# A change to a kernel

A Trainium2 kernel in Tile for eight cores. Each change is traced through the code before it is run; then its result is given, and at the end why.

## The reference

~~~python
import numpy as np
import jax
import jax.numpy as jnp
def _softmax(x, axis=-1):
    return jax.nn.softmax(x, axis=axis)
def _gelu(x):
    return jax.nn.gelu(x, approximate=True)
def _silu(x):
    return jax.nn.silu(x)
def _sigmoid(x):
    return jax.nn.sigmoid(x)
def _layernorm(x, axis=-1, eps=1e-05):
    m = jnp.mean(x, axis=axis, keepdims=True)
    v = jnp.var(x, axis=axis, keepdims=True)
    return (x - m) / jnp.sqrt(v + eps)
def _scatter_add(tgt, idx, src, axis=0):
    return tgt.at[idx].add(src)
def _segment_sum(src, seg, n):
    return jax.ops.segment_sum(src, seg, n)
kernel_name = 'mk_xattn_ffn_d1_seqx_r4_246e97'
def setup_float32(seed: int=0):
    np.random.seed(seed)
    _w = jnp.asarray
    def _rec_inputs():
        import jax
        import jax.numpy as jnp
        _rk = jax.random.key(0)
        x = -0.0003929 + 0.9999 * jax.random.normal(jax.random.fold_in(_rk, 1), (2, 1024, 256), jnp.float32)
        _lenS = 1024 - jax.random.randint(jax.random.fold_in(_rk, 7), (2,), 0, max(1, 1024 // 4) + 1, jnp.int32)
        _lenS2 = 77 - jax.random.randint(jax.random.fold_in(_rk, 8), (2,), 0, max(1, 77 // 4) + 1, jnp.int32)
        _ctx_1024P = jax.random.normal(jax.random.fold_in(_rk, 11), (2, 16, 256), jnp.float32)
        _ctx_1024c = jax.random.dirichlet(jax.random.fold_in(_rk, 511), 0.3 * jnp.ones((16,), jnp.float32), (2, 77))
        _ctx_1024t = jnp.einsum('bsk,bkd->bsd', _ctx_1024c, _ctx_1024P)
        _ctx_1024t = _ctx_1024t * jax.lax.rsqrt(jnp.mean(jnp.square(_ctx_1024t)) + 1e-12) * 0.953939
        ctx_1024 = 2.81802e-05 + 1.00001 * (_ctx_1024t + 0.3 * jax.random.normal(jax.random.fold_in(_rk, 611), (2, 77, 256), jnp.float32))
        return (x, ctx_1024)
    x, ctx_1024 = _rec_inputs()
    def _L0_xattn_setup():
        import jax, jax.numpy as jnp
        import numpy as np
        B, LQ, LKV, D = (8, 512, 512, 256)
        key = jax.random.key(0)
        k1, k2, k3, k4, k5, k6, k7 = jax.random.split(key, 7)
        s = 1.0 / np.sqrt(D)
        return {'query': jax.random.normal(k1, (B, LQ, D), jnp.float32), 'key': jax.random.normal(k2, (B, LKV, D), jnp.float32), 'value': jax.random.normal(k3, (B, LKV, D), jnp.float32), 'Wq': jax.random.uniform(k4, (D, D), jnp.float32, -s, s), 'bq': jax.random.uniform(k5, (D,), jnp.float32, -s, s), 'Wk': jax.random.uniform(k6, (D, D), jnp.float32, -s, s), 'bk': jax.random.uniform(k7, (D,), jnp.float32, -s, s), 'scale_factor': 32, 'dropout_p': 0}
    _L0_xattn_all = _L0_xattn_setup()
    _L0_xattn_in = {k: v for k, v in _L0_xattn_all.items() if k in ('Wq', 'bq', 'Wk', 'bk')}
    del _L0_xattn_all
    def _L0_ffn_setup():
        import jax, jax.numpy as jnp
        import numpy as np
        B, S, D, E, F = (2, 512, 256, 8, 1024)
        key = jax.random.key(0)
        ks = jax.random.split(key, 4)
        return {'hidden_states': jax.random.normal(ks[0], (B, S, D), dtype=jnp.float32), 'Wr': jax.random.normal(ks[1], (D, E), dtype=jnp.float32) * (1.0 / np.sqrt(D)), 'W1': jax.random.normal(ks[2], (E, D, F), dtype=jnp.float32) * (1.0 / np.sqrt(D)), 'b1': jnp.zeros((E, F), dtype=jnp.float32), 'W2': jax.random.normal(ks[3], (E, F, D), dtype=jnp.float32) * (1.0 / np.sqrt(F)), 'b2': jnp.zeros((E, D), dtype=jnp.float32)}
    _L0_ffn_all = _L0_ffn_setup()
    _L0_ffn_in = {k: v for k, v in _L0_ffn_all.items() if k in ('Wr', 'W1', 'b1', 'W2', 'b2')}
    del _L0_ffn_all
    return {'x': x, 'ctx_1024': ctx_1024, 'L0_xattn_Wq': _L0_xattn_in['Wq'], 'L0_xattn_bq': _L0_xattn_in['bq'], 'L0_xattn_Wk': _L0_xattn_in['Wk'], 'L0_xattn_bk': _L0_xattn_in['bk'], 'L0_ffn_Wr': _L0_ffn_in['Wr'], 'L0_ffn_W1': _L0_ffn_in['W1'], 'L0_ffn_b1': _L0_ffn_in['b1'], 'L0_ffn_W2': _L0_ffn_in['W2'], 'L0_ffn_b2': _L0_ffn_in['b2']}
def reference_float32(x, ctx_1024, L0_xattn_Wq, L0_xattn_bq, L0_xattn_Wk, L0_xattn_bk, L0_ffn_Wr, L0_ffn_W1, L0_ffn_b1, L0_ffn_W2, L0_ffn_b2):
    import jax
    import jax.numpy as jnp
    def _L0_xattn_ref(query, key, value, Wq, bq, Wk, bk, scale_factor, dropout_p):
        import jax, jax.numpy as jnp
        import numpy as np
        B, LQ, LKV, D = (8, 512, 512, 256)
        q = jnp.einsum('bld,ed->ble', query, Wq) + bq
        k = jnp.einsum('bld,ed->ble', key, Wk) + bk
        scores = jnp.einsum('bqd,bkd->bqk', q, k) / jnp.float32(scale_factor)
        attn = jax.nn.softmax(scores, axis=-1)
        return jnp.einsum('bqk,bkd->bqd', attn, value)
    def _L0_ffn_ref(hidden_states, Wr, W1, b1, W2, b2):
        import jax, jax.numpy as jnp
        import numpy as np
        B, S, D, E, F = (2, 512, 256, 8, 1024)
        b, s, d = hidden_states.shape
        e = Wr.shape[1]
        x = hidden_states.reshape(b * s, d)
        router_logits = x @ Wr
        router_probs = jax.nn.softmax(router_logits, axis=-1)
        expert_idx = jnp.argmax(router_probs, axis=-1)
        p_max = jnp.max(router_probs, axis=-1, keepdims=True)
        def expert_mlp(w1, bb1, w2, bb2):
            h = jax.nn.gelu(x @ w1 + bb1, approximate=False)
            return h @ w2 + bb2
        outs = jax.vmap(expert_mlp)(W1, b1, W2, b2)
        onehot = jax.nn.one_hot(expert_idx, e, dtype=x.dtype)
        next_states = jnp.einsum('te,etd->td', onehot, outs)
        out = p_max * next_states
        return out.reshape(b, s, d)
    x = x + _L0_xattn_ref(_layernorm(x, axis=-1), ctx_1024, ctx_1024, L0_xattn_Wq, L0_xattn_bq, L0_xattn_Wk, L0_xattn_bk, 32, 0)
    x = x + _L0_ffn_ref(_layernorm(x, axis=-1), L0_ffn_Wr, L0_ffn_W1, L0_ffn_b1, L0_ffn_W2, L0_ffn_b2)
    return x
_drawn_inputs = setup_float32
def setup_float32(seed=0):
    import zlib
    import numpy as np
    out = dict(_drawn_inputs(seed))
    spreads = {'L0_ffn_b1': (0.0, 0.352), 'L0_ffn_b2': (0.0, 0.1)}
    factors = {'L0_xattn_bq': 7.953, 'L0_xattn_bk': 8.0}
    for name, (base, spread) in spreads.items():
        noise = np.random.default_rng([zlib.crc32(name.encode()), seed]).standard_normal(out[name].shape)
        drawn = base * np.exp(spread * noise) if base else spread * noise
        out[name] = jnp.asarray(drawn.astype(out[name].dtype))
    for name, factor in factors.items():
        out[name] = (out[name] * factor).astype(out[name].dtype)
    return out
def setup_inputs():
    return {k: jnp.asarray(v).astype(jnp.bfloat16) for k, v in setup_float32(0).items()}
def reference(**inputs):
    out = reference_float32(**{k: v.astype(jnp.float32) for k, v in inputs.items()})
    return jax.tree.map(lambda v: v.astype(jnp.bfloat16), out)
~~~

## The kernel

This version passes the check below.

~~~python
from concourse import mybir
import concourse.bass as bass
from concourse.libnrt import PhysicalAddress, logical_to_physical_core_id
from concourse.replica_groups import get_dma_mask_from_physical
BF = mybir.dt.bfloat16
F32 = mybir.dt.float32
I16 = mybir.dt.int16
I32 = mybir.dt.int32
U32 = mybir.dt.uint32
PE_, ACT_, DVE_ = mybir.EngineType.PE, mybir.EngineType.Activation, mybir.EngineType.DVE
ALU = mybir.AluOpType
ACTF = mybir.ActivationFunctionType
AX = mybir.AxisListType
NC8 = ("core_a", "core_b", "hbm")
L = 77
C = 96
E = 8
def input_shard_spec():
    return {"x": (None, NC8, None)}
def kernel(tc, ins, outs):
    nc = tc.nc
    x, ctx = ins["x"], ins["ctx_1024"]
    Wq, bq, Wk, bk = (ins["L0_xattn_" + n] for n in ("Wq", "bq", "Wk", "bk"))
    Wr, W1, b1, W2, b2 = (ins["L0_ffn_" + n] for n in ("Wr", "W1", "b1", "W2", "b2"))
    out = outs[0]
    V, S, G, T = nc.vector, nc.scalar, nc.gpsimd, nc.tensor
    groups = [list(range(8))]
    with (
        tc.sbuf_pool(name="sb", bufs=1) as sb,
        tc.psum_pool(name="psy", bufs=1) as psy,
        tc.psum_pool(name="ps", bufs=6) as ps,
    ):
        cnt = [0]
        def sbt(shape, dt, name):
            return sb.tile(shape, dt, name=name)
        def pst(shape, dt=F32):
            cnt[0] += 1
            return ps.tile(shape, dt, tag="ps", name=f"ps{cnt[0]}")
        def scopy(o, i):
            S.activation(o, i, ACTF.Copy)
        ms = tc.manual_schedule()
        ms.__enter__()
        xt = sbt([128, 2, 256], BF, "xt")
        ct = sbt([L, 2, 256], BF, "ct")
        wq = sbt([128, 2, 256], BF, "wq")
        wk = sbt([128, 2, 256], BF, "wk")
        wr = sbt([128, 2, 8], BF, "wr")
        rqk = sbt([4, 128], BF, "rqk")
        rb1 = sbt([64, 128], BF, "rb1")
        o3 = sbt([C + 8, 256], BF, "o3")
        w1 = sbt([128, E, 2, 1024], BF, "w1")
        w2 = sbt([128, E, 8, 256], BF, "w2")
        S.preload_act_table_set("natural_log_exp_and_others")
        nc.sync.dma_start(out=xt[:], in_=x.rearrange("b t d -> t b d"))
        nc.scalar.dma_start(out=wk[:], in_=Wk.rearrange("(k p) d -> p k d", p=128))
        nc.sync.dma_start(out=wq[:], in_=Wq.rearrange("(k p) d -> p k d", p=128))
        nc.scalar.dma_start(out=ct[:], in_=ctx.rearrange("b t d -> t b d"))
        nc.sync.dma_start(out=rqk[0:2, :], in_=bq.rearrange("(k p) -> k p", p=128))
        nc.scalar.dma_start(out=rqk[2:4, :], in_=bk.rearrange("(k p) -> k p", p=128))
        def load_w1(e):
            nc.sync.dma_start(out=w1[:, e], in_=W1[e].rearrange("(k p) f -> p k f", p=128))
        def load_w2(e, cuts=(0, 8)):
            for f0, f1 in zip(cuts[:-1], cuts[1:]):
                f = slice(f0, f1)
                nc.sync.dma_start(out=w2[:, e, f], in_=W2[e].rearrange("(k p) d -> p k d", p=128)[:, f])
        for e in range(E - 2):
            load_w1(e)
            load_w2(e)
            if e == 1:
                nc.sync.dma_start(out=o3[C:C + 8, :], in_=b2[:, :])
        load_w1(E - 2)
        load_w1(E - 1)
        load_w2(E - 2, (0, 4, 8))
        load_w2(E - 1, (0, 4, 6, 8))
        pid = nc.partition_id([mybir.EngineType.SP, ACT_])
        ident = sbt([128, 128], BF, "ident")
        ones = sbt([128, 128], BF, "ones")
        zeros = sbt([128, 128], BF, "zeros")
        pw = sbt([128, 2], F32, "pw")
        mean_w = sbt([128, 128], BF, "mean_w")
        eights = sbt([128, 128], BF, "eights")
        w8f = sbt([128, 8], F32, "w8f")
        w8r = sbt([1, 8], BF, "w8r")
        upper8 = sbt([128, 128], BF, "upper8")
        slot = sbt([128, E, C], I16, "slot")
        NCH = 7
        chn = [128, 128, 128, C, C, C, C]
        slotc = sbt([128, NCH], F32, "slotc")
        wrc = sbt([128, 2, 8], F32, "wrc")
        wrh = sbt([128, 2, 2, 9], BF, "wrh")
        V.memset(ones[:], 1.0)
        V.memset(zeros[:], 0.0)
        V.memset(pw[:], 1e-5)
        V.memset(mean_w[:], 1.0 / 256)
        V.memset(eights[:], 8.0)
        V.memset(wrh[:, 0, :, 8:9], -1.0 / 256)
        V.memset(wrh[:, 1, :, 8:9], 0.0)
        G.affine_select(out=ident[:], in_=ones[:], compare_op=ALU.is_equal, fill=0.0,
                        base=0, pattern=[[-1, 128]], channel_multiplier=1)
        nc.gpsimd.dma_start(out=wr[:], in_=Wr.rearrange("(k p) e -> p k e", p=128))
        nc.gpsimd.dma_start(out=rb1[:], in_=b1.rearrange("e (k p) -> (e k) p", p=128))
        G.iota(w8f[:], pattern=[[-1, 8]], base=8, channel_multiplier=0,
               allow_small_or_imprecise_dtypes=True)
        G.tensor_copy(w8r[:], w8f[0:1, :])
        G.affine_select(out=upper8[:], in_=eights[:], compare_op=ALU.is_gt, fill=0.0,
                        base=0, pattern=[[1, 128]], channel_multiplier=-1)
        def warm(n):
            pw_ = pst([128, 64])
            for _ in range(n):
                T.matmul(pw_[:], ones[:], ones[:, 0:64], start=True, stop=True)
        fall = [sbt([128, 7, 256], BF, f"fall{b}") for b in range(2)]
        st = sbt([128, 2, 6], F32, "st")
        mv = sbt([128, 2, 2], F32, "mv")
        ve = sbt([128, 2], F32, "ve")
        r1 = sbt([128, 2], F32, "r1")
        xn = sbt([128, 2, 256], BF, "xn")
        xT = sbt([128, 2, 2, 128], BF, "xT")
        A = sbt([128, 2, 256], BF, "A")
        ctxT = sbt([128, 2, 2, L], BF, "ctxT")
        bqk = sbt([128, 4], BF, "bqk")
        b1c = sbt([128, 64], BF, "b1c")
        uv = sbt([128, 4], F32, "uv")
        vb = sbt([128, 2, 128], BF, "vb")
        M = sbt([128, 2, 2, L], BF, "M")
        xnT = sbt([128, 2, 2, 128], BF, "xnT")
        warm(36)
        for b in range(2):
            V.bn_stats(st[:, b], xt[:, b])
        for b in range(2):
            V.bn_aggr(mv[:, b], st[:, b])
        S.activation(ve[:], mv[:, :, 1], ACTF.Ln, bias=pw[:, 0:1])
        S.activation(r1[:], ve[:], ACTF.Exp, scale=-0.5)
        px = pst([128, 2, 2, 128], BF)
        for b in range(2):
            for k in range(2):
                T.transpose(px[:, b, k, :], xt[:, b, k * 128:(k + 1) * 128], ident[:])
        for b in range(2):
            V.tensor_scalar(xn[:, b], xt[:, b], mv[:, b, 0:1], r1[:, b:b + 1], ALU.subtract, ALU.mult)
        scopy(xT[:], px[:])
        warm(10)
        pas = [None, None]
        for m in (1, 0):
            pas[m] = pst([128, 256])
            for k in range(2):
                T.matmul(pas[m][:], wk[:, k, m * 128:(m + 1) * 128], wq[:, k, :], start=(k == 0), stop=(k == 1))
        V.tensor_scalar(A[:, 1, :], pas[1][:], 1.0 / 32, None, ALU.mult)
        S.activation(A[:, 0, :], pas[0][:], ACTF.Copy, scale=1.0 / 32)
        pr = pst([128, 4], BF)
        T.transpose(pr[:], rqk[:], ident[:4, :4])
        pc = pst([128, 2, 2, L + 1], BF)
        for k in range(2):
            for b in range(2):
                T.transpose(pc[:, k, b, 0:L], ct[:, b, k * 128:(k + 1) * 128], ident[:L, :L])
        pwr = pst([128, 8])
        for k in range(2):
            T.matmul(pwr[:], mean_w[:], wr[:, k, :], start=(k == 0), stop=(k == 1))
        V.tensor_copy(bqk[:], pr[:])
        V.tensor_copy(ctxT[:], pc[:, :, :, 0:L])
        pxn = pst([128, 2, 2, 128], BF)
        for b in range(2):
            for k in range(2):
                T.transpose(pxn[:, b, k, :], xn[:, b, k * 128:(k + 1) * 128], ident[:])
        V.tensor_copy(xnT[:], pxn[:])
        puv = pst([128, 4])
        for m in range(2):
            for k in range(2):
                T.matmul(puv[:, m:m + 1], wk[:, k, m * 128:(m + 1) * 128], bqk[:, k:k + 1], start=(k == 0), stop=(k == 1))
        for m in range(2):
            for k in range(2):
                T.matmul(puv[:, 2 + m:3 + m], wq[:, k, m * 128:(m + 1) * 128], bqk[:, 2 + k:3 + k], start=(k == 0), stop=(k == 1))
        V.tensor_scalar(uv[:], puv[:], 1.0 / 32, None, ALU.mult)
        G.tensor_copy(vb[:], uv[:, 0:2].unsqueeze(2).to_broadcast([128, 2, 128]))
        warm(4)
        pms = [pst([128, 2, L]) for _ in range(2)]
        for m in range(2):
            for k in (1, 0):
                T.matmul(pms[m][:], A[:, k, m * 128:(m + 1) * 128], ctxT[:, k, :, :], start=(k == 1), stop=(k == 0))
        S.activation(M[:, 0], pms[0][:], ACTF.Identity, bias=uv[:, 2:3])
        V.tensor_scalar(M[:, 1], pms[1][:], uv[:, 3:4], None, ALU.add)
        V.tensor_tensor(wrc[:], wr[:], pwr[:].unsqueeze(1).to_broadcast([128, 2, 8]), ALU.subtract)
        V.tensor_copy(wrh[:, 0, :, 0:8], wrc[:])
        V.tensor_tensor(wrh[:, 1, :, 0:8], wrc[:], wrh[:, 0, :, 0:8], ALU.subtract)
        G.iota(slot[:], pattern=[[-1, E], [8, C]], base=8, channel_multiplier=0)
        for j, p0, n, base in ((3, 0, 4, 4), (0, 0, 1, 8), (0, 96, 1, 7), (1, 0, 1, 8 * 32 + 7), (1, 64, 1, 6),
                               (2, 0, 1, 5 - 8 * 32), (2, 0, -1, 8 * 64 + 6)):
            p1_ = 128 if n > 0 else 32
            G.iota(slotc[p0:p1_, j:j + abs(n)], pattern=[[-1, abs(n)]], base=base, channel_multiplier=8,
                   allow_small_or_imprecise_dtypes=True)
        warm(10)
        psc = pst([128, 2, L])
        for b in range(2):
            for k in range(2):
                T.matmul(psc[:, b], xnT[:, b, k, :], M[:, k, b, :], start=(k == 0), stop=False)
            for k in range(2):
                T.matmul(psc[:, b], vb[:, k, :], ctxT[:, k, b, :], start=False, stop=(k == 1))
        g = sbt([L, 2, 2, 9], BF, "g")
        pg = pst([L, 2, 9])
        for b in range(2):
            for i in range(4):
                k, h_ = i // 2, i % 2
                T.matmul(pg[:, b, :], ctxT[:, k, b, :], wrh[:, h_, k, :], start=(i == 0), stop=(i == 3))
        nmx = sbt([128, 2], F32, "nmx")
        Pe = sbt([128, 2, L], F32, "Pe")
        P = sbt([128, 2, L], BF, "P")
        sm = sbt([128, 2], F32, "sm")
        rs = sbt([128, 2], F32, "rs")
        PT = sbt([L, 2, 128], BF, "PT")
        V.tensor_reduce(nmx[:], psc[:], AX.X, ALU.max, negate=True)
        V.tensor_copy(g[:, 0], pg[:])
        V.tensor_tensor(g[:, 1], pg[:], g[:, 0], ALU.subtract)
        for b in range(2):
            S.activation(Pe[:, b], psc[:, b], ACTF.Exp, bias=nmx[:, b:b + 1], accum_out=sm[:, b:b + 1])
        pys = [psy.tile([128, 256], F32, name=f"py{b}") for b in range(2)]
        for b in range(2):
            T.matmul(pys[b][:], ident[:], xt[:, b], start=True, stop=False, skip_group_check=True)
        plg = pst([128, 2, 9])
        T.matmul(plg[:], zeros[:], ones[:, 0:18], start=True, stop=False, skip_group_check=True)
        for b in range(2):
            for i in range(4):
                k, h_ = i // 2, i % 2
                T.matmul(plg[:, b], xT[:, b, k, :], wrh[:, h_, k, :], start=False, stop=False, skip_group_check=True)
        warm(18)
        V.reciprocal(rs[:], sm[:])
        V.tensor_tensor(P[:], Pe[:], rs[:].unsqueeze(2).to_broadcast([128, 2, L]), ALU.mult)
        ppt = pst([L, 2, 128], BF)
        for b in range(2):
            T.transpose(ppt[:, b], P[:, b], ident[:])
        V.tensor_copy(PT[:], ppt[:])
        warm(6)
        for b in range(2):
            for h_ in range(2):
                T.matmul(plg[:, b], PT[:, b], g[:, h_, b, :], start=False, stop=(h_ == 1), skip_group_check=True)
        for b in range(2):
            T.matmul(pys[b][:], PT[:, b], ct[:, b, :], start=False, stop=False, skip_group_check=True)
        warm(20)
        lm = sbt([128, 2], F32, "lm")
        lmn = sbt([128, 2], F32, "lmn")
        ew = sbt([128, 2, 8], F32, "ew")
        code = sbt([128, 2], F32, "code")
        oh = sbt([128, 2, 8], BF, "oh")
        ohr = sbt([128, 2, 8], F32, "ohr")
        pos = sbt([128, 2], F32, "pos")
        nmu = sbt([128, 2], F32, "nmu")
        mu = sbt([128, 2], F32, "mu")
        nmr = sbt([128, 1], F32, "nmr")
        lg = sbt([128, 2, 8], F32, "lg")
        sq = sbt([128, 256], F32, "sq")
        ssq = sbt([128, 2], F32, "ssq")
        ve2 = sbt([128, 2], F32, "ve2")
        r2 = sbt([128, 2], F32, "r2")
        h = sbt([128, 2, 256], BF, "h")
        nb2 = sbt([128, 2], F32, "nb2")
        el = sbt([128, 2, 8], F32, "el")
        pe = sbt([128, 2], F32, "pe")
        pmx = sbt([128, 2], F32, "pmx")
        ohg = sbt([128, 2, 8], BF, "ohg")
        Sm = sbt([128, 2, E, C], BF, "Sm")
        r8 = sbt([128, 2], F32, "r8")
        dg = sbt([128, 3, 2, 128], BF, "dg")
        posr = sbt([128, 2, 128], F32, "posr")
        gater = sbt([128, 2, 128], F32, "gater")
        V.tensor_copy(nmu[:], plg[:, :, 8])
        V.tensor_reduce(lm[:], plg[:, :, 0:8], AX.X, ALU.max)
        for b in range(2):
            S.activation(sq[:], pys[b][:], ACTF.Square, bias=nmu[:, b:b + 1], accum_out=ssq[:, b:b + 1])
        for b in range(2):
            V.scalar_tensor_tensor(ew[:, b], plg[:, b, 0:8], lm[:, b:b + 1], w8f[:], ALU.is_equal, ALU.mult)
        V.tensor_reduce(code[:], ew[:], AX.X, ALU.max)
        V.tensor_tensor(oh[:], w8f[:].unsqueeze(1).to_broadcast([128, 2, 8]),
                        code[:].unsqueeze(2).to_broadcast([128, 2, 8]), ALU.is_equal)
        V.tensor_scalar(mu[:], nmu[:], -1.0, None, ALU.mult)
        V.tensor_scalar(lmn[:], lm[:], -1.0, None, ALU.mult)
        V.tensor_copy(lg[:], plg[:, :, 0:8])
        S.activation(ve2[:], ssq[:], ACTF.Ln, bias=pw[:, 0:1], scale=1.0 / 256)
        S.activation(r2[:], ve2[:], ACTF.Exp, scale=-0.5)
        prk = pst([128, 2, 8])
        T.matmul(prk[:], zeros[:], ones[:, 0:16], start=True, stop=False, skip_group_check=True)
        for b in range(2):
            T.matmul(prk[:, b], ones[0:1, :], w8r[:], start=False, stop=False, skip_group_check=True)
        T.matmul(prk[:, 1], eights[:], oh[:, 0], start=False, stop=False, skip_group_check=True)
        for b in range(2):
            T.matmul(prk[:, b], upper8[:], oh[:, b], start=False, stop=True, skip_group_check=True)
        warm(16)
        prb = pst([128, 64], BF)
        T.transpose(prb[:], rb1[:], ident[:64, :64])
        pcnt = pst([128, 8])
        for b in range(2):
            T.matmul(pcnt[:], ones[:], oh[:, b], start=(b == 0), stop=(b == 1))
        warm(14)
        for b in range(2):
            V.tensor_tensor_reduce(ohr[:, b], oh[:, b], prk[:, b], 1.0, 0.0, ALU.mult, ALU.add, pos[:, b:b + 1])
        G.tensor_tensor(nmr[:], nmu[:, 1:2], r2[:, 1:2], ALU.mult)
        G.tensor_tensor(nb2[:], lmn[:], r2[:], ALU.mult)
        def build_s(hf):
            for b in range(2):
                V.tensor_scalar(Sm[:, b, hf * 4:hf * 4 + 4], slot[:, hf * 4:hf * 4 + 4], pos[:, b:b + 1], None, ALU.is_equal)
        build_s(0)
        G.tensor_tensor(r8[:], pos[:], code[:], ALU.subtract)
        for b in range(2):
            G.tensor_scalar(dg[:, 0, b], ident[:], r8[:, b:b + 1], None, ALU.mult)
            G.tensor_scalar(dg[:, 1, b], ident[:], code[:, b:b + 1], None, ALU.mult)
        S.activation(h[:, 1], pys[1][:], ACTF.Identity, bias=nmr[:], scale=r2[:, 1:2])
        V.tensor_scalar(h[:, 0], pys[0][:], mu[:, 0:1], r2[:, 0:1], ALU.subtract, ALU.mult)
        build_s(1)
        for b in range(2):
            S.activation(el[:, b], lg[:, b], ACTF.Exp, bias=nb2[:, b:b + 1], scale=r2[:, b:b + 1],
                         accum_out=pe[:, b:b + 1])
        V.tensor_copy(b1c[:], prb[:])
        V.reciprocal(pmx[:], pe[:])
        for b in range(2):
            G.tensor_scalar(dg[:, 2, b], ident[:], pmx[:, b:b + 1], None, ALU.mult)
            G.tensor_scalar(ohg[:, b], oh[:, b], pmx[:, b:b + 1], None, ALU.mult)
        key = sbt([128, 8], F32, "key")
        m8 = sbt([128, 8], F32, "m8")
        i8 = sbt([128, 8], U32, "i8")
        ef = sbt([128, 2], F32, "ef")
        kB = sbt([128, 1], F32, "kB")
        sel = sbt([128, 1], F32, "sel")
        dif = sbt([128, 1], F32, "dif")
        d2 = sbt([128, 1], F32, "d2")
        mB = sbt([128, 1], F32, "mB")
        ovd = sbt([128, 2], F32, "ovd")
        ovi = sbt([128, 2], I32, "ovi")
        ovn = sbt([128, 2], I32, "ovn")
        hs = sbt([128, 2, E, C], BF, "hs")
        pds = {}
        for hf in range(2):
            for k in range(2):
                pd = pst([128, 4, C])
                pds[hf, k] = pd
                for b in range(2):
                    T.matmul(pd[:], h[:, b, k * 128:(k + 1) * 128], Sm[:, b, hf * 4:hf * 4 + 4, :],
                             start=(b == 0), stop=(b == 1))
        V.tensor_copy(hs[:, 0, 0:4, :], pds[0, 0][:])
        scopy(hs[:, 1, 0:4, :], pds[0, 1][:])
        V.scalar_tensor_tensor(key[:], pcnt[:], 8.0, w8f[:], ALU.mult, ALU.add)
        V.max(m8[:], key[:])
        V.max_index(i8[:], m8[:], key[:])
        G.tensor_copy(ef[:], i8[:, 0:2])
        V.tensor_scalar(kB[:], m8[:, 0:1], float(8 * C), None, ALU.subtract)
        V.tensor_tensor(sel[:], kB[:], m8[:, 1:2], ALU.is_gt)
        V.tensor_tensor(mB[:], kB[:], m8[:, 1:2], ALU.max)
        G.tensor_scalar(ovd[:], ef[:], float(8 * C), None, ALU.subtract)
        G.tensor_tensor(dif[:], ef[:, 0:1], ef[:, 1:2], ALU.subtract)
        G.tensor_scalar(d2[:], dif[:], float(8 * C), sel[:, 0:1], ALU.subtract, ALU.mult)
        G.tensor_scalar(dif[:], dif[:], sel[:, 0:1], None, ALU.mult)
        G.tensor_tensor(ovd[:, 1:2], ovd[:, 1:2], d2[:], ALU.add)
        G.tensor_tensor(ef[:, 1:2], ef[:, 1:2], dif[:], ALU.add)
        G.tensor_copy(ovi[:], ef[:])
        G.tensor_copy(ovn[:, 0:1], m8[:, 0:1])
        G.tensor_copy(ovn[:, 1:2], mB[:])
        STs = sbt([128, NCH, 2, 128], BF, "STs")
        def rows_of(i0, i1, dst, copy):
            pb = pst([128, 2, 128])
            for i in range(i0, i1):
                T.matmul(pb[:], ones[:], dg[:, i], start=(i == i0), stop=(i == i1 - 1))
            copy(dst[:], pb[:])
        def build_st(j):
            n = chn[j]
            V.scalar_tensor_tensor(STs[0:n, j], posr[0:n], slotc[0:n, j:j + 1], gater[0:n], ALU.is_equal, ALU.mult)
        def b2_prep():
            po_ = pst([8, 2, 128], BF)
            for b in range(2):
                T.transpose(po_[:, b, :], ohg[:, b], ident[:])
            V.tensor_copy(STs[C:C + 8, 3], po_[:])
        gls = {}
        osb = {}
        oT = sbt([128, 2, 6 * C], BF, "oT")
        def mm1(e):
            gl = sb.tile([128, 8, C], BF, tag="gl", bufs=4, name=f"gl{e}")
            gls[e] = gl
            for hf in range(2):
                p1 = pst([128, 4, C])
                for j in range(4):
                    ft = hf * 4 + j
                    for k in range(2):
                        T.matmul(p1[:, j], w1[:, e, k, ft * 128:(ft + 1) * 128], hs[:, k, e, :],
                                 start=(k == 0), stop=(k == 1))
                z = sb.tile([128, 4, C], BF, tag="z", bufs=4, name=f"z{e}{hf}")
                V.tensor_tensor(z[:], p1[:], b1c[:, e * 8 + hf * 4:e * 8 + hf * 4 + 4].unsqueeze(2).to_broadcast([128, 4, C]), ALU.add)
                S.activation(gl[:, hf * 4:hf * 4 + 4], z[:], ACTF.Gelu)
        def mm2(e):
            p2 = pst([128, 2, C])
            for k in range(2):
                for ft in range(8):
                    T.matmul(p2[:, k], w2[:, e, ft, k * 128:(k + 1) * 128], gls[e][:, ft], start=(ft == 0), stop=(ft == 7))
            scopy(oT[:, :, e * C:(e + 1) * C], p2[:])
        def turn(j):
            n = chn[j]
            s0 = sum(chn[:j])
            po = pst([n, 2, 128], BF)
            for k in range(2):
                T.transpose(po[:, k], oT[:, k, s0:s0 + n], ident[:])
            o = o3 if j == 3 else sb.tile([128, 256], BF, tag="o", bufs=4, name=f"o{j}")
            osb[j] = o
            scopy(o[0:n, :], po[:].rearrange("p k d -> p (k d)"))
        def comb(j):
            n = C + 8 if j == 3 else chn[j]
            for b in range(2):
                T.matmul(pys[b][:], STs[0:n, j, b, :], osb[j][0:n, :], start=False, stop=False, skip_group_check=True)
        mm1(0)
        V.tensor_copy(hs[:, 0, 4:8, :], pds[1, 0][:])
        scopy(hs[:, 1, 4:8, :], pds[1, 1][:])
        mm1(1)
        mm1(2)
        mm2(0)
        rows_of(0, 2, posr, V.tensor_copy)
        rows_of(2, 3, gater, V.tensor_copy)
        mm1(3)
        mm2(1)
        build_st(0)
        b2_prep()
        mm1(4)
        mm2(2)
        turn(0)
        build_st(1)
        mm2(3)
        turn(1)
        comb(0)
        mm1(5)
        build_st(2)
        mm2(4)
        turn(2)
        comb(1)
        build_st(3)
        mm2(5)
        turn(3)
        comb(2)
        mm1(6)
        build_st(4)
        turn(4)
        comb(3)
        mm1(7)
        build_st(5)
        build_st(6)
        p6 = pst([C, 256])
        for ft in range(8):
            T.matmul(p6[:], gls[E - 2][:, ft], w2[:, E - 2, ft, :], start=(ft == 0), stop=(ft == 7))
        osb[NCH - 2] = sb.tile([128, 256], BF, tag="o", bufs=4, name="o5")
        scopy(osb[NCH - 2][0:C, :], p6[:])
        comb(NCH - 3)
        ov_ps = [pst([128, 256]), pst([C, 2, 128], BF), pst([128, 4, C]), pst([128, 4, C])]
        def overflow(w):
            e = nc.values_load(ovi[0:1, w:w + 1], engines=[PE_, DVE_], min_val=0, max_val=E - 1,
                               skip_runtime_bounds_check_because="an index from max_index over 8 experts")
            pw_ = sb.tile([128, 2], F32, name=f"ov_pos{w}")
            V.tensor_scalar(pw_[:], pos[:], ovd[:, w:w + 1], None, ALU.add)
            s2 = sb.tile([128, 2, C], BF, name=f"ov_s{w}")
            g2 = sb.tile([128, 2, C], BF, name=f"ov_g{w}")
            for b in range(2):
                V.tensor_scalar(s2[:, b], slot[:, 0], pw_[:, b:b + 1], None, ALU.is_equal)
                V.tensor_scalar(g2[:, b], slot[:, 0], pw_[:, b:b + 1], pmx[:, b:b + 1], ALU.is_equal, ALU.mult)
            b1e = sb.tile([128, 8], BF, name=f"ov_b{w}")
            V.tensor_copy(b1e[:], b1c[:].rearrange("p (e f) -> p e f", e=E)[:, bass.ds(e, 1), :].rearrange("p o f -> p (o f)"))
            pd = ov_ps[0][:, 0:2 * C].rearrange("p (k c) -> p k c", k=2)
            for k in range(2):
                for b in range(2):
                    T.matmul(pd[:, k], h[:, b, k * 128:(k + 1) * 128], s2[:, b], start=(b == 0), stop=(b == 1))
            hs2 = sb.tile([128, 2, C], BF, name=f"ov_h{w}")
            V.tensor_copy(hs2[:], pd)
            pt_ = ov_ps[1]
            for b in range(2):
                T.transpose(pt_[:, b, :], g2[:, b], ident[:])
            st2 = sb.tile([C, 2, 128], BF, name=f"ov_st{w}")
            V.tensor_copy(st2[:], pt_[:])
            gl2 = sb.tile([128, 8, C], BF, name=f"ov_gl{w}")
            z2 = sb.tile([128, 8, C], BF, name=f"ov_z{w}")
            for hf in range(2):
                p1 = ov_ps[2 + hf]
                for j in range(4):
                    ft = hf * 4 + j
                    for k in range(2):
                        T.matmul(p1[:, j], w1[:, bass.ds(e, 1), k, ft * 128:(ft + 1) * 128].rearrange("p o f -> p (o f)"),
                                 hs2[:, k], start=(k == 0), stop=(k == 1))
                V.tensor_tensor(z2[:, hf * 4:hf * 4 + 4], p1[:],
                                b1e[:, hf * 4:hf * 4 + 4].unsqueeze(2).to_broadcast([128, 4, C]), ALU.add)
                S.activation(gl2[:, hf * 4:hf * 4 + 4], z2[:, hf * 4:hf * 4 + 4], ACTF.Gelu)
            p2 = ov_ps[0][0:C, :]
            for ft in range(8):
                T.matmul(p2, gl2[:, ft], w2[:, bass.ds(e, 1), ft, :].rearrange("p o f -> p (o f)"),
                         start=(ft == 0), stop=(ft == 7))
            o2 = sb.tile([C, 256], BF, name=f"ov_o{w}")
            V.tensor_copy(o2[:], p2)
            for b in range(2):
                T.matmul(pys[b][:], st2[:, b, :], o2[:], start=False, stop=True, skip_group_check=True)
        why = "a token count"
        n0 = nc.values_load(ovn[0:1, 0:1], engines=[PE_, ACT_, DVE_], min_val=0, max_val=4095,
                            skip_runtime_bounds_check_because=why)
        with tc.If(n0 > 8 * C + 8):
            overflow(0)
            n1 = nc.values_load(ovn[0:1, 1:2], engines=[PE_, ACT_, DVE_], min_val=0, max_val=4095,
                                skip_runtime_bounds_check_because=why)
            with tc.If(n1 > 8 * C + 8):
                overflow(1)
        last = [pst([C, 128]) for _ in range(2)]
        def mm2_last(k, fts):
            for ft in fts:
                T.matmul(last[k][:], gls[E - 1][:, ft], w2[:, E - 1, ft, k * 128:(k + 1) * 128],
                         start=(ft == 0), stop=(ft == 7))
        o_last = [sbt([C, 128], BF, f"o_last{k}") for k in range(2)]
        fins = [sbt([128, 256], BF, f"fin{b}") for b in range(2)]
        mm2_last(0, range(4))
        mm2_last(1, range(4))
        comb(NCH - 2)
        mm2_last(0, range(4, 8))
        V.tensor_copy(o_last[0][:], last[0][:])
        mm2_last(1, range(4, 8))
        scopy(o_last[1][:], last[1][:])
        for k in range(2):
            for b in range(2):
                T.matmul(pys[b][:, k * 128:(k + 1) * 128], STs[0:C, NCH - 1, b, :], o_last[k][:], start=False,
                         stop=(k == 1), skip_group_check=True)
        V.tensor_copy(fins[0][:], pys[0][:])
        scopy(fins[1][:], pys[1][:])
        ms.__exit__(None, None, None)
        pieces = [(b, slice(q * 64, q * 64 + 64)) for b in range(2) for q in range(2)]
        with tc.If(pid == 0):
            nc.sync.dma_start(out=out[0, 0:128, :], in_=fins[0][:])
            nc.scalar.dma_start(out=out[1, 0:128, :], in_=fins[1][:])
        with tc.collective(replica_groups=groups, shared_outs=[f[:] for f in fall], sems=4) as cc:
            for arm in tc.SwitchCoreId([mybir.EngineType.Pool], n=128):
                rank = arm.logical % 8
                phys = [logical_to_physical_core_id(arm.logical - rank + r, arm.node_id_4) for r in range(8)]
                root = PhysicalAddress.from_phys(phys[0], node_id=arm.pa.node_id)
                if rank != 0:
                    for i, (b, q) in enumerate(pieces):
                        cc.remote_dma(
                            fall[b][q, rank - 1], fins[b][q, :], remote_sem=cc.sems[i], pid=root.pnc,
                            routing_id=root.rid, dma_engine_mask=get_dma_mask_from_physical(arm.pa.phys, root.phys))
                else:
                    cc.wait_entry_barrier(synchronizes=[f[:] for f in fall])
                    total = sum(get_dma_mask_from_physical(p, root.phys).bit_count() for p in phys[1:])
                    for i, (b, q) in enumerate(pieces):
                        cc.wait_inc(cc.sems[i], total, acquire=[fall[b][q]])
        with tc.If(pid == 0):
            for i, (b, q) in enumerate(pieces):
                (nc.sync, nc.scalar)[i % 2].dma_start(out=out[b, 128:, :].rearrange("(r t) d -> t r d", t=128)[q], in_=fall[b][q])
~~~

## The check

Each version is built for the chip and then run in the instruction-level simulator with its race detector on. The run must end, and the outputs must be finite and agree with the reference within bounds. A version can fail by a data race, a semaphore race, a deadlock, NaN or inf, wrong values, a read of memory that it has not written, or a refusal by the build. The simulator fills memory that was never written with NaN and refuses most reads of bytes that still belong to an earlier tile. Tile gives a tile its slot at its first write; tiles of one tag take their slots in the order in which the code first writes them, while other ready work may be reordered; a deadlock over slots is found when the kernel is built.

## Change 1, to the kernel above

~~~diff
--- before.py
+++ after.py
@@ -63,11 +63,15 @@
             for f0, f1 in zip(cuts[:-1], cuts[1:]):
                 f = slice(f0, f1)
                 nc.sync.dma_start(out=w2[:, e, f], in_=W2[e].rearrange("(k p) d -> p k d", p=128)[:, f])
-        for e in range(E - 2):
+        for e in range(E - 4):
             load_w1(e)
             load_w2(e)
             if e == 1:
                 nc.sync.dma_start(out=o3[C:C + 8, :], in_=b2[:, :])
+        load_w1(E - 4)
+        load_w1(E - 3)
+        load_w2(E - 4)
+        load_w2(E - 3)
         load_w1(E - 2)
         load_w1(E - 1)
         load_w2(E - 2, (0, 4, 8))
@@ -415,9 +419,9 @@
         turn(0)
         build_st(1)
         mm2(3)
+        mm1(5)
         turn(1)
         comb(0)
-        mm1(5)
         build_st(2)
         mm2(4)
         turn(2)
@@ -436,9 +440,10 @@
         p6 = pst([C, 256])
         for ft in range(8):
             T.matmul(p6[:], gls[E - 2][:, ft], w2[:, E - 2, ft, :], start=(ft == 0), stop=(ft == 7))
+            if ft == 3:
+                comb(NCH - 3)
         osb[NCH - 2] = sb.tile([128, 256], BF, tag="o", bufs=4, name="o5")
         scopy(osb[NCH - 2][0:C, :], p6[:])
-        comb(NCH - 3)
         ov_ps = [pst([128, 256]), pst([C, 2, 128], BF), pst([128, 4, C]), pst([128, 4, C])]
         def overflow(w):
             e = nc.values_load(ovi[0:1, w:w + 1], engines=[PE_, DVE_], min_val=0, max_val=E - 1,
@@ -510,28 +515,34 @@
             for b in range(2):
                 T.matmul(pys[b][:, k * 128:(k + 1) * 128], STs[0:C, NCH - 1, b, :], o_last[k][:], start=False,
                          stop=(k == 1), skip_group_check=True)
-        V.tensor_copy(fins[0][:], pys[0][:])
-        scopy(fins[1][:], pys[1][:])
+        for b in range(2):
+            V.tensor_copy(fins[b][:, 0:128], pys[b][:, 0:128])
+            scopy(fins[b][:, 128:256], pys[b][:, 128:256])
         ms.__exit__(None, None, None)
-        pieces = [(b, slice(q * 64, q * 64 + 64)) for b in range(2) for q in range(2)]
+        allp = slice(0, 128)
+        pieces = [(1, 3, b, allp) for b in range(2)]
+        pieces += [(4, 4, b, slice(q * 64, q * 64 + 64)) for b in range(2) for q in range(2)]
         with tc.If(pid == 0):
             nc.sync.dma_start(out=out[0, 0:128, :], in_=fins[0][:])
             nc.scalar.dma_start(out=out[1, 0:128, :], in_=fins[1][:])
-        with tc.collective(replica_groups=groups, shared_outs=[f[:] for f in fall], sems=4) as cc:
+        with tc.collective(replica_groups=groups, shared_outs=[f[:] for f in fall], sems=len(pieces)) as cc:
             for arm in tc.SwitchCoreId([mybir.EngineType.Pool], n=128):
                 rank = arm.logical % 8
                 phys = [logical_to_physical_core_id(arm.logical - rank + r, arm.node_id_4) for r in range(8)]
                 root = PhysicalAddress.from_phys(phys[0], node_id=arm.pa.node_id)
+                masks = [get_dma_mask_from_physical(p, root.phys) for p in phys]
                 if rank != 0:
-                    for i, (b, q) in enumerate(pieces):
-                        cc.remote_dma(
-                            fall[b][q, rank - 1], fins[b][q, :], remote_sem=cc.sems[i], pid=root.pnc,
-                            routing_id=root.rid, dma_engine_mask=get_dma_mask_from_physical(arm.pa.phys, root.phys))
+                    for i, (r0, n, b, q) in enumerate(pieces):
+                        if r0 <= rank < r0 + n:
+                            cc.remote_dma(fall[b][q, rank - 1], fins[b][q, :], remote_sem=cc.sems[i],
+                                          pid=root.pnc, routing_id=root.rid, dma_engine_mask=masks[rank])
                 else:
                     cc.wait_entry_barrier(synchronizes=[f[:] for f in fall])
-                    total = sum(get_dma_mask_from_physical(p, root.phys).bit_count() for p in phys[1:])
-                    for i, (b, q) in enumerate(pieces):
-                        cc.wait_inc(cc.sems[i], total, acquire=[fall[b][q]])
+                    for i, (r0, n, b, q) in enumerate(pieces):
+                        cc.wait_inc(cc.sems[i], sum(m.bit_count() for m in masks[r0:r0 + n]),
+                                    acquire=[fall[b][q, r0 - 1:r0 - 1 + n]])
         with tc.If(pid == 0):
-            for i, (b, q) in enumerate(pieces):
-                (nc.sync, nc.scalar)[i % 2].dma_start(out=out[b, 128:, :].rearrange("(r t) d -> t r d", t=128)[q], in_=fall[b][q])
+            for i, (r0, n, b, q) in enumerate(pieces):
+                (nc.sync, nc.scalar)[i % 2].dma_start(
+                    out=out[b, r0 * 128:(r0 + n) * 128, :].rearrange("(r t) d -> t r d", t=128)[q],
+                    in_=fall[b][q, r0 - 1:r0 - 1 + n])
~~~

### Trace

1. The hunks in order.
 - Weight loads: the loop over `e` now stops at `E - 4`. Experts 4 and 5 load as w1[4], w1[5], w2[4], w2[5].
 - `mm1(5)` moves ahead of `turn(1)` and `comb(0)`. It touches tags `gl`, `z`, `ps`.
 - `comb(NCH - 3)`, that is `comb(4)`, moves inside the `p6` chain after `ft == 3`. It touches both `pys` banks.
 - The final copies: each `fins[b]` is filled by V in columns 0:128 and by S in columns 128:256, both reading `pys[b]`.
 - `pieces` becomes six tuples `(r0, n, b, q)`, with `sems=6`, a `masks` list, a rank filter, new wait totals and new acquire slices.
 - The output DMAs are cut by rank range.

2. Loads. `range(4)` gives experts 0 to 3 with both weights, and `if e == 1` still loads b2 once. The four added calls cover w1[4], w1[5], w2[4], w2[5], and the old lines cover 6 and 7. Sixteen weight blocks are written, each once, at the same addresses. The moved loads remain before their readers in program order, so `mm1(5)` and `mm2(4)` get dependencies on them. No expert is missing.

3. Can `mm1(5)` take its `gl` slot where it now stands? The tag has `bufs=4`: gl0 to gl3 fill it, gl4 replaces gl0 and gl5 replaces gl1. The only reader of gl1 is `mm2(1)`, written before `mm1(4)`. gl6 needs gl2 (`mm2(2)`, earlier) and gl7 needs gl3 (`mm2(3)`, earlier). At `mm1(5)` the live ones are gl4 and gl5 only, since `mm2(3)` already stands before it. The slots close.

4. `z` has four slots, and each tile is read by the Gelu issued directly after its write. `ps` has six: the sequence is now p2 of `mm2(3)`, two p1 of `mm1(5)`, po of `turn(1)`, p2 of `mm2(4)`, po of `turn(2)`. Every one has its copy on V or S written straight after its matmuls, before any later tile six places on. In the V queue, `build_st(1)` is followed by the two z adds and then `build_st(2)`; none of these waits on a later PE instruction. No cycle appears.

5. Data of the moved call: `mm1(5)` reads `hs[:, k, 5, :]`, written by `V.tensor_copy(hs[:, 0, 4:8, :]...)` and `scopy(hs[:, 1, 4:8, :]...)` after `mm1(0)`. `turn(1)` reads oT columns 128 to 255, from experts 1 and 2, whose `mm2` are already written. `comb(0)` reads `osb[0]` and STs chunk 0, both earlier. Nothing is read before it exists.

6. `comb(4)` in the middle of `p6`. The chain has `start=(ft == 0)`, and at ft 3 two matmuls with `start=False` go to `pys[0]` and `pys[1]`. Could they disturb the partial sum of p6? `psy` holds two one-bank tiles and `ps` six one-bank tiles, eight banks in all. The Trainium skill's PSUM page says that the accumulation bits are cleared and set within the bank written, so the p6 bits are untouched and ft 4 to 7 still add.

7. Operands of that `comb(4)`: `STs[0:96, 4]` comes from `build_st(4)` and `osb[4]` from `turn(4)`, both before `mm1(7)`. The `o` tag is written as o0, o1, o2, o4, o5; o5 takes the slot of o0, last read in `comb(0)`. It does not need the slot of o4. `osb[5]` is assigned after the loop and `comb(5)` comes later. The move is an addition in a different order within fp32, no more.

8. The split evacuation. The last matmuls write columns 0:128 of both `pys` for k = 0, then 128:256 for k = 1. V reading `pys[0][:, 0:128]` concerns only k = 0 bytes, while PE may still be writing k = 1 in the same bank. Does that collide? All matmuls are earlier in the code, and Tile's bank tracking serializes any pair of two engines on one bank within a tensor, disjoint columns included.

9. The same question for V against S: `V.tensor_copy(fins[b][:, 0:128], pys[b][:, 0:128])` and `scopy(... 128:256 ...)` read one bank and the same quadrants. The Trainium skill's PSUM page counts read against read as a collision. The two views belong to one tile `py{b}`, so the bank-level tracking puts S behind V for b = 0 and again for b = 1. V may take `pys[1]` while S has `pys[0]`; those are different banks. The conflict closes through the bank dependency, at a cost in time only. The writes in `fins[b]` cover 0:256 without overlap.

10. Consumers of `fins`: core 0's output DMAs and the `remote_dma` calls read whole rows. They follow both writers in program order, so they depend on both V and S.

11. The pieces by hand: index 0 is (1, 3, 0, 0:128), 1 is (1, 3, 1, 0:128), 2 and 3 are (4, 4, 0, halves), 4 and 5 are (4, 4, 1, halves). Rank 1 passes `1 <= 1 < 4` and sends 0 and 1 into `fall[b][0:128, 0]`. Rank 3 writes column 2. Rank 4 fails that test, passes `4 <= 4 < 8`, and sends 2 to 5 into column 3. Rank 7 writes column 6. Every byte of `fall` is written exactly once.

12. Semaphore totals: semaphores 0 and 1 receive one DMA each from ranks 1, 2, 3, and the wait is the sum over `masks[1:4]`. Semaphores 2 to 5 receive one from ranks 4 to 7, and the wait is over `masks[4:8]`. The former total was over `phys[1:]` with the same mask function, so one DMA still counts its mask's bits. Sender and waiter use equal masks, `masks[rank]` having the arguments `phys[rank], root.phys`; `phys[rank]` is the physical id of `arm.logical`. Each semaphore has one wait, for its full count, so no partial fill can meet it.

13. Is a 128-partition remote DMA different in count from a 64-partition one? The increments are taken from the mask's engines, as before, and both 64 and 128 divide alike over 16 or fewer power-of-two engines. The body of `get_dma_mask_from_physical` is left out. It is also newly called for `phys[0]` against itself; that entry is never used in any slice, and whether the call itself is accepted cannot be settled from printed lines.

14. Acquire and output: for `r0 = 1` the acquire is `fall[b][0:128, 0:3]`, and the DMA writes out rows 128:512 from the same slice, shape [128, 3, 256] on both sides. For `r0 = 4` it is `fall[b][q, 3:7]` into rows 512:1024, shape [64, 4, 256]. With core 0's own rows 0:128 the 1024 rows are covered. Each read lies exactly inside one acquired region.

15. Nothing found fails. The riskiest access is the pair of V and S reads of one `pys[b]` bank, closed by Tile's same-bank serialization; next is the six-semaphore accounting, closed by `sum(m.bit_count() for m in masks[r0:r0 + n])` matching the filter `r0 <= rank < r0 + n`. The residue is the self-mask call in step 13. The forecast is a pass.

Verdict before the run: it passes the check (chance of passing: 87 in 100).

### Result

The version passed the check.

## Why change 1 passed

A near version gave wrong values:

~~~text
AssertionError: relative error 7.057199e-01 > 2e-2
assert 0.7057199179714272 < 0.02
~~~

From that version to this one (the hunks that bear on the fault; 3 others are left out):

~~~diff
--- before.py
+++ after.py
@@ -110,5 +114,4 @@
                 T.matmul(pw_[:], ones[:], ones[:, 0:64], start=True, stop=True)
         fall = [sbt([128, 7, 256], BF, f"fall{b}") for b in range(2)]
-        for f_ in fall: V.memset(f_[:], 0.0)
         st = sbt([128, 2, 6], F32, "st")
         mv = sbt([128, 2, 2], F32, "mv")
@@ -512,28 +516,33 @@
                 T.matmul(pys[b][:, k * 128:(k + 1) * 128], STs[0:C, NCH - 1, b, :], o_last[k][:], start=False,
                          stop=(k == 1), skip_group_check=True)
-        V.tensor_copy(fins[0][:], pys[0][:])
-        scopy(fins[1][:], pys[1][:])
+        for b in range(2):
+            V.tensor_copy(fins[b][:, 0:128], pys[b][:, 0:128])
+            scopy(fins[b][:, 128:256], pys[b][:, 128:256])
         ms.__exit__(None, None, None)
-        pieces = [(b, slice(q * 64, q * 64 + 64)) for b in range(2) for q in range(2)]
+        allp = slice(0, 128)
+        pieces = [(1, 3, b, allp) for b in range(2)]
+        pieces += [(4, 4, b, slice(q * 64, q * 64 + 64)) for b in range(2) for q in range(2)]
         with tc.If(pid == 0):
             nc.sync.dma_start(out=out[0, 0:128, :], in_=fins[0][:])
             nc.scalar.dma_start(out=out[1, 0:128, :], in_=fins[1][:])
-        with tc.collective(replica_groups=groups, shared_outs=[f[:] for f in fall], sems=4) as cc:
+        with tc.collective(replica_groups=groups, shared_outs=[f[:] for f in fall], sems=len(pieces)) as cc:
             for arm in tc.SwitchCoreId([mybir.EngineType.Pool], n=128):
                 rank = arm.logical % 8
                 phys = [logical_to_physical_core_id(arm.logical - rank + r, arm.node_id_4) for r in range(8)]
                 root = PhysicalAddress.from_phys(phys[0], node_id=arm.pa.node_id)
-                if rank in (1,4,5,):
-                    for i, (b, q) in enumerate(pieces):
-                        cc.remote_dma(
-                            fall[b][q, rank - 1], fins[b][q, :], remote_sem=cc.sems[i], pid=root.pnc,
-                            routing_id=root.rid, dma_engine_mask=get_dma_mask_from_physical(arm.pa.phys, root.phys))
-                elif rank != 0: cc.wait_entry_barrier(synchronizes=[f[:] for f in fall])
+                masks = [get_dma_mask_from_physical(p, root.phys) for p in phys]
+                if rank != 0:
+                    for i, (r0, n, b, q) in enumerate(pieces):
+                        if r0 <= rank < r0 + n:
+                            cc.remote_dma(fall[b][q, rank - 1], fins[b][q, :], remote_sem=cc.sems[i],
+                                          pid=root.pnc, routing_id=root.rid, dma_engine_mask=masks[rank])
                 else:
                     cc.wait_entry_barrier(synchronizes=[f[:] for f in fall])
-                    total = sum(get_dma_mask_from_physical(p, root.phys).bit_count() for p in [phys[i] for i in (1,4,5,)])
-                    for i, (b, q) in enumerate(pieces):
-                        cc.wait_inc(cc.sems[i], total, acquire=[fall[b][q]])
+                    for i, (r0, n, b, q) in enumerate(pieces):
+                        cc.wait_inc(cc.sems[i], sum(m.bit_count() for m in masks[r0:r0 + n]),
+                                    acquire=[fall[b][q, r0 - 1:r0 - 1 + n]])
         with tc.If(pid == 0):
-            for i, (b, q) in enumerate(pieces):
-                (nc.sync, nc.scalar)[i % 2].dma_start(out=out[b, 128:, :].rearrange("(r t) d -> t r d", t=128)[q], in_=fall[b][q])
+            for i, (r0, n, b, q) in enumerate(pieces):
+                (nc.sync, nc.scalar)[i % 2].dma_start(
+                    out=out[b, r0 * 128:(r0 + n) * 128, :].rearrange("(r t) d -> t r d", t=128)[q],
+                    in_=fall[b][q, r0 - 1:r0 - 1 + n])
~~~

The easiest place to break is the split of senders into two groups: every one of ranks 1 to 7 must still fill its column of `fall` on core 0. Two lines keep this: `if rank != 0:` with `if r0 <= rank < r0 + n:`. The tuples `(1, 3, b, allp)` take ranks 1 to 3, and the `(4, 4, b, ...)` tuples take ranks 4 to 7 in two halves. So columns 0 to 6 are all written, once each.

The near version sends only under `if rank in (1,4,5,):`, and its `total` counts only those three. Ranks 2, 3, 6 and 7 send nothing. `for f_ in fall: V.memset(f_[:], 0.0)` makes their columns zero, and the output DMAs copy all seven columns out. Four of eight equal row blocks are then zero, for which the error, if it is a ratio of norms over the whole output, should be near sqrt(4/8) = 0.7071; the message prints 7.057199e-01. The run ended because the counts matched the senders that were left.

The rule comes from the code: the ranks sending, the counts announced and the rows copied out must name the same set. Here `masks[r0:r0 + n]`, the rank filter and `fall[b][q, r0 - 1:r0 - 1 + n]` use one pair `r0, n`. The memset is gone, so the filter's full coverage is the only thing that gives those bytes a value.

The trace in hindsight. Step 11 decided it, with steps 12 and 14: the filter, totals and slices cover ranks 1 to 7, which is what the near version lacks. Step 15 ranked that second, behind the V and S reads of one bank.

Step 7 is false in "an addition in a different order within fp32": `comb(4)` still comes after `comb(3)` and before the overflow and `comb(5)`, so the order of additions into each `pys[b]` is unchanged. Only its place beside the `p6` chain, in another bank, moved.

Step 13 rested on the left-out body of `get_dma_mask_from_physical` and guessed how 64 and 128 partitions divide. The pass settles that the self-mask call is accepted and the counts suffice in the simulator; the chip is not run.

To carry over. When a gather to one core is cut into rank groups, recount that the send filter, the announced total, the acquired slice and the output rows name the same ranks and together cover every sender. A zero fill of the landing buffer turns a missing sender that the announced total leaves out too into finite wrong values.
